# A change to a kernel

A Trainium2 kernel in Tile. Each change is traced through the code before it is run; then its result is given, and at the end why.

## The inputs

The reference program's inputs, by name, type and shape:

~~~text
x: float32 [16, 256, 256]
ctx_1024: float32 [16, 256, 256]
L0_xattn_gamma_media: float32 [256]
L0_xattn_beta_media: float32 [256]
L0_xattn_gamma_lat: float32 [256]
L0_xattn_beta_lat: float32 [256]
L0_xattn_Wq: float32 [256, 1024]
L0_xattn_bq: float32 [1024]
L0_xattn_Wkv: float32 [256, 2048]
L0_xattn_bkv: float32 [2048]
L0_xattn_Wo: float32 [1024, 256]
L0_xattn_bo: float32 [256]
L0_ffn_W1: float32 [1024, 256]
L0_ffn_b1: float32 [1024]
L0_ffn_W2: float32 [256, 1024]
L0_ffn_b2: float32 [256]
L0_ffn_scale: float32 []
L1_xattn_Wq_w: float32 [256, 256]
L1_xattn_Wq_b: float32 [256]
L1_xattn_Wk_w: float32 [256, 256]
L1_xattn_Wk_b: float32 [256]
L1_xattn_Wv_w: float32 [256, 256]
L1_xattn_Wv_b: float32 [256]
L1_ffn_Wg: float32 [8, 256, 256]
L1_ffn_Wu: float32 [8, 256, 256]
L1_ffn_Wd: float32 [8, 256, 256]
L1_ffn_Wr: float32 [256, 8]
L1_ffn_temperature: float32 [1]
~~~

## The kernel

This version passes the check below. Parts that the changes do not touch are left out, as marked.

~~~python
import math
from contextlib import ExitStack
import numpy as np
import concourse.bass as bass
import concourse.tile as tile
from concourse import mybir
from concourse._compat import with_exitstack
from concourse.bass import ts
from concourse.masks import make_identity
F32 = mybir.dt.float32
U32 = mybir.dt.uint32
I32 = mybir.dt.int32
AF = mybir.ActivationFunctionType
ALU = mybir.AluOpType
AX = mybir.AxisListType
P = 128
EPS = 1e-5
GOLDEN_CENTER = 1.0 / math.e
GOLDEN_LOWER = float(np.float32(0.5 - math.log(4.0 / 3.0)))
Z_LOWER = math.log(GOLDEN_LOWER / (1.0 - GOLDEN_LOWER))
@with_exitstack
def xattn_ffn_kernel(
# ... lines 23 to 31 left out
):
    nc = tc.nc
    B, S, D = x.shape
    INNER = Wq.shape[1]
    DH = 128
    H = INNER // DH
    HID = W1.shape[0]
    E = Wg.shape[0]
    I = Wg.shape[2]
    DC = D // P
    TC = S // P
    HC = HID // P
    IC = I // P
    J = 2 * S
    JC = J // P
    NT = B * TC
    QB = 32
    QP = P // QB
    QS0 = DH ** -0.5
    QS1 = 1.0 / math.sqrt(D)
    const = ctx.enter_context(tc.tile_pool(name="const", bufs=1))
    keep = ctx.enter_context(tc.tile_pool(name="keep", bufs=1))
    small = ctx.enter_context(tc.tile_pool(name="small", bufs=4))
    wk = ctx.enter_context(tc.tile_pool(name="work_c", bufs=1))
    psum = ctx.enter_context(tc.tile_pool(name="psum", bufs=2, space=bass.MemoryType.PSUM))
    dram = ctx.enter_context(tc.tile_pool(name="dram", bufs=3, space=bass.MemoryType.DRAM))
    def mm_tile(n, name):
        return psum.tile([P, n], F32, tag="mm", bufs=6, name=name, padded_shape=[P, 512])
    DONE = object()
# ... lines 61 to 63 left out
    def mm(out, lhsT, rhs, **kw):
        nc.tensor.matmul(out, lhsT, rhs, **kw)
        Clock.pe += max(0.38, 1.667e-3 * math.prod(out.shape[1:]))
    def turned(out, in_, identity):
        nc.tensor.transpose(out, in_, identity)
        Clock.pe += 0.11
    class Job:
        def __init__(self, units):
            self.units, self.ready, self.done = units, 0.0, False
        def unit(self):
            wait = next(self.units, DONE)
            if wait is DONE:
                self.done = True
            else:
                self.ready = Clock.pe + (wait or 0.0)
    line = []
    def apart(ins, group, others=()):
        for g in (group, *others):
            tc.declare_no_dep(
                ins.ins, group=g, reason="rows of one group go to different places"
            )
        tc.add_to_no_dep_group(group, ins.ins)
        nc.gpsimd.nop()
    def gap(least=0.8, stand=0.0):
        t = Clock.pe
        while Clock.pe - t < least:
            line[:] = [j for j in line if not j.done]
            if not line:
                return
            job = next((j for j in line if j.ready <= Clock.pe), None)
            if job is None:
                soon = min(j.ready for j in line)
                if soon > Clock.pe + stand:
                    return
                Clock.pe = soon
                continue
            job.unit()
        line[:] = [j for j in line if not j.done]
    ctx.enter_context(tc.manual_schedule())
    ident = const.tile([P, P], F32, name="ident")
    make_identity(nc, ident)
    mhalf = const.tile([P, TC], F32, name="mhalf")
    nc.gpsimd.memset(mhalf, -0.5)
    c_off = const.tile([P, 1], F32, name="c_off")
    nc.gpsimd.memset(c_off, 0.5 - GOLDEN_CENTER)
    before = const.tile([P, E, E], F32, name="before")
    nc.gpsimd.memset(before, 1.0)
    nc.gpsimd.affine_select(
        out=before, in_=before, compare_op=ALU.is_gt, fill=0.0,
        base=0, pattern=[[1, E], [-1, E]], channel_multiplier=0,
    )
    ones = const.tile([P, P], F32, name="ones")
    nc.gpsimd.memset(ones, 1.0)
    below = const.tile([P, P], F32, name="below")
    nc.gpsimd.memset(below, 1.0)
    nc.gpsimd.affine_select(
        out=below, in_=below, compare_op=ALU.is_gt, fill=0.0,
        base=0, pattern=[[1, P]], channel_multiplier=-1,
    )
    PARTS = (10, 6)
    NTOKS = [n * S for n in PARTS]
    CAPS = [n // 2 for n in NTOKS]
    number = const.tile([P, NT], F32, name="number")
    from_end = const.tile([P, NT], F32, name="from_end")
    next_slot = const.tile([P, 2, E], F32, name="next_slot")
    limit = const.tile([P, 2, E], F32, name="limit")
    def numbers(to, pattern, base, by_row):
        nc.gpsimd.iota(
            to, pattern=pattern, base=base, channel_multiplier=by_row,
            allow_small_or_imprecise_dtypes=True,
        )
# ... lines 135 to 145 left out
    N_FIRST = 6
    cvecs, at = [], {}
    def load_vectors(part, engine):
        n_rows = sum(v.shape[0] // P for _, v in part)
        k = len(cvecs)
        rows = wk.tile(
            [n_rows, P], F32, tag=("yp", "q1T")[k], name=f"rows_{k}",
            padded_shape=[n_rows, (D, DC * S)[k]],
        )
        cvecs.append(const.tile([P, n_rows], F32, name=f"cvec_{k}"))
        r = 0
        for key, v in part:
            n = v.shape[0] // P
            engine.dma_start(rows[r : r + n, :], v.rearrange("(n p) -> n p", p=P))
            at[key] = (k, r)
            r += n
        return rows
    def turn_vectors(k, rows):
        n_rows = cvecs[k].shape[1]
        vec_ps = mm_tile(P, f"vec_ps_{k}")
        turned(vec_ps[:, :n_rows], rows, ident[:n_rows, :n_rows])
        nc.vector.tensor_copy(cvecs[k], vec_ps[:, :n_rows])
    def col(key, i):
        k, r = at[key]
        return cvecs[k][:, r + i : r + i + 1]
    bq_s = const.tile([P, H], F32, name="bq_s")
    def row_everywhere(v, name):
        t = const.tile([P, v.shape[0]], F32, name=name)
        nc.sync.dma_start(t, v.partition_broadcast(P))
        return t
    W1T = keep.tile([P, DC, HID], F32, name="W1T")
    W2T = keep.tile([P, HC, D], F32, name="W2T")
    M1 = keep.tile([P, DC, D], F32, name="M1")
    u1 = keep.tile([P, DC], F32, name="u1")
    g1 = keep.tile([P, D], F32, name="g1")
    g0 = keep.tile([P, 1], F32, name="g0")
    WvT = keep.tile([P, DC, D], F32, name="WvT")
    Wr_sb = keep.tile([P, DC, E], F32, name="Wr_sb")
    ROW = D + E + 1
    slots_d = [
        dram.tile([E * n, ROW], F32, tag=f"slots_d{k}", bufs=1, name=f"slots_d_{k}")
# ... lines 187 to 189 left out
    def ln_stats(src, tag):
        st = small.tile([P, TC, 6], F32, tag=f"st{tag}", bufs=2, name=f"st_{tag}")
        mv = small.tile([P, TC, 2], F32, tag=f"mv{tag}", bufs=2, name=f"mv_{tag}")
        for c in range(TC):
            nc.vector.bn_stats(st[:, c, :], src[:, c, :])
            nc.vector.bn_aggr(mv[:, c, :], st[:, c, :])
        return mv
    def ln_rstd(mv, tag):
        rs = small.tile([P, TC], F32, tag=f"rs{tag}", bufs=2, name=f"rs_{tag}")
        nc.gpsimd.tensor_scalar(rs, mv[:, :, 1], EPS, None, ALU.add)
        nc.gpsimd.tensor_tensor(rs, rs, mhalf, ALU.pow)
        return rs
    def ln_apply(dst, src, mv, rs):
        for c in range(TC):
            nc.vector.tensor_scalar(
                dst[:, c, :], src[:, c, :], mv[:, c, 0:1], rs[:, c : c + 1],
                ALU.subtract, ALU.mult,
            )
    def tr_tile(name):
        return mm_tile(4 * P, name).rearrange("p (a t) -> p a t", t=P)
    def transposed(src, name):
        t = tr_tile(name)
        for d in range(DC):
            for c in range(TC):
                turned(t[:, d * TC + c, :], src[:, c, ts(d, P)], ident)
        return t.rearrange("p (d c) t -> p d (c t)", d=DC)
    def to_blocks(pool, src, C, tag, bufs, name, most=None):
        tb = pool.tile(
            [P, C * D], F32, tag=tag, bufs=bufs, name=name, padded_shape=[P, most or C * D]
        )
        tb = tb.rearrange("p (m d c s) -> p m d c s", m=QP, d=DC, c=C)
        for c in range(C):
            nc.vector.transpose(
                tb.rearrange("p m d c s -> p d m c s")[:, :, :, c, :],
                src[:, c, 0:D].rearrange("p (d m r) -> p d m r", d=DC, m=QP),
            )
        hop = dram.tile([P, QP, DC * C * QB], F32, tag=f"{tag}{C}", name=f"hop_{name}")
        nc.sync.dma_start(hop, tb.rearrange("p m d c s -> p m (d c s)"))
        return hop
    def from_blocks(dst, hop):
        from_ = hop.rearrange("(a r) m f -> m r a f", r=QB)
        for m in range(QP):
            nc.sync.dma_start(dst[ts(m, QB)].rearrange("r a d c s -> r a (d c s)"), from_[m])
    def in_order(t):
        return t.rearrange("p a d c s -> p d c a s")
    SENT, LANDED = 6.5, 7.5
    def plus_row(x_b, row):
        nc.gpsimd.tensor_tensor(
            x_b, x_b, row.unsqueeze(1).to_broadcast([P, TC, D]), ALU.add
        )
    def advance(gen):
        return gen is not None and next(gen, DONE) is not DONE
    def drain(gen):
        while advance(gen):
            pass
    HG = H // 2
    NI = HID // D
    NA = D // NI
    behind_exp, behind_fetch = [], []
    lasting = {}
    def chain(b, A, behind):
        x_b, outT, cT = A.xs[b], A.outT[b], A.ctxT[b]
        def stats(c, tag, mv):
            st = small.tile([P, 6], F32, tag=f"st{tag}", bufs=2, name=f"st_{tag}_{b}_{c}")
            nc.vector.bn_stats(st, x_b[:, c, :])
            nc.vector.bn_aggr(mv[:, c, :], st)
        def mv_tile(tag):
            return small.tile([P, TC, 2], F32, tag=f"mv{tag}", bufs=2, name=f"mv_{tag}_{b}")
        hopped = b < B - 2
        def raw_tile(tag, name):
            return wk.tile([P, QP, DC, TC, QB], F32, tag=tag, name=name)
        def turned_tile(src, tag, name):
            t = wk.tile([P, DC, S], F32, tag=tag, bufs=1, name=name)
            nc.scalar.copy(t, transposed(src, f"{name}_p"))
            return t
        mv = mv_tile("b")
        for c in range(TC):
            px = mm_tile(D, f"px_{b}_{c}")
            for h in range(H):
                mm(px, outT[h][:, ts(c, P)], A.Wo[:, h, :], start=(h == 0), stop=(h == H - 1))
                if h == H // 2 - 1:
                    yield
            nc.vector.tensor_tensor(x_b[:, c, :], px, x_b[:, c, :], ALU.add)
            stats(c, "b", mv)
            if c < TC - 1:
                yield
        A.projected.add(b)
        rs = ln_rstd(mv, "b")
        yield 2.5
        while behind is not None and b - 1 not in A.fed:
            yield 0.4
        y = wk.tile([P, TC, D], F32, tag="y", name=f"yb_{b}")
        ln_apply(y, x_b, mv, rs)
        yp = wk.tile([32, NI, NA], F32, tag="yp", name=f"yp_{b}")
        nc.vector.tensor_copy(yp, y[0:32, 0, :].rearrange("p (a c) -> p c a", c=NI))
        if hopped:
            hop = to_blocks(wk, y, TC, "tbc", 1, f"yb_{b}_b")
        ev_d = dram.tile([2 * NI, D], F32, tag="ev_d", name=f"ev_d_{b}")
        nc.sync.dma_start(ev_d[0:NI, :], y[1 : 2 * NI : 2, 0, :])
        nc.sync.dma_start(
            ev_d[NI : 2 * NI, :], yp[1 + 2 * NI : 4 * NI : 2, :, :].rearrange("p c a -> p (c a)")
        )
        ev = wk.tile([P, 2 * NI, D], F32, tag="ev", name=f"ev_{b}")
        landed = []
        def rows_everywhere(half):
            nc.sync.dma_start(
                ev[:, ts(half, NI)].rearrange("p n d -> p (n d)"),
                ev_d[ts(half, NI)].rearrange("n d -> (n d)").partition_broadcast(P),
            )
            landed.append(Clock.pe + 8.0)
        behind_fetch.extend([lambda: rows_everywhere(0), lambda: rows_everywhere(1)])
        plus_row(x_b, lasting["b2"])
        if hopped:
            yield SENT
            yTb = raw_tile("yT", f"ybT_{b}")
            from_blocks(yTb, hop)
            yT, latents = in_order(yTb), yTb[:, 0, :, 0, :]
            there = Clock.pe + LANDED
        else:
            yield 2.2
            yT = latents = turned_tile(y, "yT", f"ybT_{b}")
            there = Clock.pe + 2.5
        while not landed:
            yield 0.2
        yield max(landed[0], there) - Clock.pe
        while behind is not None and b - 1 not in A.fed_forward:
            yield 0.4
        od = wk.tile([P, DC, 2 * NI], F32, tag="od", name=f"od_{b}")
        nc.vector.tensor_scalar(
            od, latents[:, :, 2 : 2 + 4 * NI : 2], lasting["scale"], None, ALU.mult
        )
        W1e = wk.tile([P, DC, NI, D], F32, tag="W1e", name=f"W1e_{b}")
        W2e = wk.tile([P, NI, DC, D], F32, tag="W2e", name=f"W2e_{b}")
        def w1_rows(i):
            for d in range(DC):
                nc.vector.scalar_tensor_tensor(
                    W1e[:, d, i, :], ev[:, i, :], od[:, d, i : i + 1], W1T[:, d, ts(i, D)],
                    ALU.mult, ALU.add,
                )
        def w2_block(c):
            for d in range(DC):
                nc.gpsimd.tensor_tensor(
                    W2e[:, c, d, :].rearrange("p (i a) -> p i a", i=NI),
                    ev[:, NI : 2 * NI, c * NA : (c + 1) * NA],
                    od[:, d, NI : 2 * NI].unsqueeze(2).to_broadcast([P, NI, NA]),
                    ALU.mult,
                )
        def w2_add(c):
            nc.vector.tensor_tensor(
                W2e[:, c].rearrange("p d o -> p (d o)"), W2e[:, c].rearrange("p d o -> p (d o)"),
                W2T[:, DC * c : DC * (c + 1), :].rearrange("p d o -> p (d o)"), ALU.add,
            )
        w1_rows(0)
        w1_rows(1)
        yield 6.0
        hT = wk.tile([P, HC, S], F32, tag="hT", name=f"hT_{b}")
        for k in range(HC):
            ph = mm_tile(S, f"ph_{b}_{k}")
            for d in range(DC):
                mm(
                    ph, W1e[:, d].rearrange("p i a -> p (i a)")[:, ts(k, P)], yT[:, d],
                    start=(d == 0), stop=(d == DC - 1),
                )
            nc.vector.tensor_scalar(hT[:, k, :], ph, col("b1", k), None, ALU.add)
            if k % 2 == 1:
                i = k // 2
                if i + 2 < NI:
                    w1_rows(i + 2)
                yield 1.0
        A.fed.add(b)
        done = []
        def gelu():
            flat_h = hT.rearrange("p k t -> p (k t)")
            nc.scalar.activation(flat_h, flat_h, AF.Gelu)
            done.append(Clock.pe + 6.8)
            Clock.act_free = Clock.pe + 8.1
        behind_exp.append(gelu)
        while len(landed) < 2:
            yield 0.2
        yield landed[1] - Clock.pe
        for c in range(NI):
            w2_block(c)
            yield 1.7
            w2_add(c)
# ... lines 374 to 378 left out
        for c in range(TC):
            pf = mm_tile(D, f"pf_{b}_{c}")
            for k in range(HC):
                mm(pf, hT[:, k, ts(c, P)], W2r[:, k, :], start=(k == 0), stop=(k == HC - 1))
                if k == HC // 2 - 1:
                    yield
            nc.vector.tensor_tensor(x_b[:, c, :], pf, x_b[:, c, :], ALU.add)
            stats(c, "q", mv)
            if c < TC - 1:
                yield
        A.fed_forward.add(b)
        rs = ln_rstd(mv, "q")
        yield 2.5
        while behind is not None and not behind.done:
            yield 0.4
        y = wk.tile([P, TC, D], F32, tag="y", name=f"yc_{b}")
        ln_apply(y, x_b, mv, rs)
        plus_row(x_b, lasting["bv1"])
        if hopped:
            hop = to_blocks(wk, y, TC, "tbc", 1, f"yc_{b}_b")
        pr = wk.tile([P, TC, S], F32, tag="pr1", name=f"pr1_{b}")
        rc = small.tile([P, TC], F32, tag="rc", bufs=2, name=f"rc_{b}")
        sent = Clock.pe + SENT
        yield
        v1 = wk.tile([P, TC, D], F32, tag="v1", name=f"v1_{b}")
        for m in range(TC):
            pv = mm_tile(D, f"pv1_{b}_{m}")
            for d in range(DC):
                mm(pv, cT[:, d, ts(m, P)], WvT[:, d, :], start=(d == 0), stop=(d == DC - 1))
            evict(v1[:, m, :], pv, None, None)
            yield
        if hopped:
            yield sent - Clock.pe
            yTc = raw_tile("raw_c", f"ycT_{b}")
            from_blocks(yTc, hop)
            there, yTc = Clock.pe + LANDED + 1.5, in_order(yTc)
        else:
            yTc = turned_tile(y, "raw_c", f"ycT_{b}")
            there = Clock.pe + 2.5
        for c in range(TC):
            nc.vector.tensor_tensor_reduce(
                out=pr[:, c, :], in0=y[:, c, :], in1=g1, op0=ALU.mult, op1=ALU.add,
                scale=1.0, scalar=g0, accum_out=rc[:, c : c + 1],
            )
        yield there - Clock.pe
        q1T = wk.tile([P, DC, S], F32, tag="q1T", name=f"q1T_{b}")
# ... lines 425 to 433 left out
        sums = []
        for c in range(TC):
            sc = mm_tile(S, f"sc1_{b}_{c}")
            for m in range(DC):
                mm(sc, q1T[:, m, ts(c, P)], cT[:, m, :], start=(m == 0), stop=(m == DC - 1))
            nm = small.tile([P, 1], F32, tag="nm1", name=f"nm1_{b}_{c}")
            nc.vector.tensor_reduce(nm, sc, AX.X, ALU.max)
            nc.vector.tensor_tensor(nm, nm, rc[:, c : c + 1], ALU.add)
            nc.vector.tensor_tensor(nm, rc[:, c : c + 1], nm, ALU.subtract)
            sm = small.tile([P, 1], F32, tag="sm1", name=f"sm1_{b}_{c}")
            nc.scalar.activation(pr[:, c, :], sc, AF.Exp, bias=nm, accum_out=sm)
            sums.append(sm)
        yield 3.0
        if hopped:
            hop = to_blocks(wk, pr, TC, "tbc", 1, f"pr1_{b}_b")
            yield SENT
            raw = raw_tile("raw_c", f"pr1T_{b}")
            from_blocks(raw, hop)
            yield LANDED
            pT = wk.tile([P, TC, S], F32, tag="pT1", bufs=1, name=f"pT1_{b}")
            for m in range(TC):
                evict(pT[:, m, :], in_order(raw)[:, m], None, None)
            yield 4.0
        else:
            pT = turned_tile(pr, "pT1", f"pT1_{b}")
            yield 2.5
        mv = mv_tile("d")
        for c in range(TC):
            ri = small.tile([P, 1], F32, tag="ri1", name=f"ri1_{b}_{c}")
            nc.vector.reciprocal(ri, sums[c])
            po = mm_tile(D, f"po1_{b}_{c}")
            for m in range(TC):
                mm(po, pT[:, m, ts(c, P)], v1[:, m, :], start=(m == 0), stop=(m == TC - 1))
            nc.vector.scalar_tensor_tensor(
                x_b[:, c, :], po, ri, x_b[:, c, :], ALU.mult, ALU.add
            )
            stats(c, "d", mv)
        rs = ln_rstd(mv, "d")
        nc.sync.dma_start(out[b].rearrange("(c p) d -> p c d", p=P), x_b)
        yield 2.8 if b < B - 1 else 6.0
        while b >= 2 and not A.tails[b - 2].done:
            yield 0.4
        row = A.row[b] = wk.tile([P, TC, ROW], F32, tag="row", bufs=2, name=f"row_{b}")
        ln_apply(row[:, :, 0:D], x_b, mv, rs)
        nc.vector.tensor_copy(row[:, :, D + E], number[:, b * TC : (b + 1) * TC])
        if hopped:
            hop = to_blocks(wk, row, TC, "tbc", 1, f"yd_{b}_b")
            yield SENT
            raw = raw_tile("raw_c", f"ydT_{b}")
            from_blocks(raw, hop)
            yield LANDED
            ydT = wk.tile([P, DC, S], F32, tag="q1T", name=f"ydT_{b}")
            for d in range(DC):
                evict(ydT[:, d, :], in_order(raw)[:, d], None, None)
            yield 4.0
        else:
            yield 1.4
            ydT = turned_tile(row, "q1T", f"ydT_{b}")
            yield 1.6
        while b >= 1 and b - 1 not in A.weighed:
            yield 0.4
        pl = mm_tile(TC * E, f"pl_{b}")
# ... lines 496 to 501 left out
        A.z[b] = wk.tile([P, TC, E], F32, tag="z", name=f"z_{b}")
# ... lines 503 to 505 left out
    def route(b, A, mine):
        while not mine.done or (b >= 1 and not A.tails[b - 1].done):
            yield 0.4
        part = 0 if b < PARTS[0] else 1
        row = A.row[b]
        def flat(a):
            return a.rearrange("p t e -> p (t e)")
        def tmp(name, shape=(P, TC, E), dt=F32):
            return small.tile(list(shape), dt, tag=name, bufs=1, name=f"{name}_{b}")
# ... lines 515 to 532 left out
        ahead, same = tmp("ahead", full), tmp("same", full)
# ... lines 534 to 546 left out
        def normalize(a, asum, to):
            nc.vector.tensor_scalar(asum, asum, 1e-8, None, ALU.max)
            nc.vector.reciprocal(asum, asum)
            nc.vector.tensor_tensor(
                to, a, asum.unsqueeze(2).to_broadcast([P, TC, E]), ALU.mult
            )
# ... lines 553 to 562 left out
        normalize(wt, wsum, wt)
        nc.vector.tensor_copy(row[:, :, D : D + E], wt)
        serves, rest = tmp("serves"), tmp("rest")
        nc.vector.tensor_scalar(flat(serves), flat(wt), 0.0, None, ALU.is_gt)
        nc.vector.tensor_scalar(flat(rest), flat(wt), 0.0, None, ALU.is_le)
        yield 12.0 if b < B - 2 else 4.0
        pn = mm_tile(2 * TC * E, f"pn_{b}")
        mm(pn[:, 0 : TC * E], below, flat(serves), start=True, stop=True)
        mm(pn[:, TC * E : 2 * TC * E], ones, flat(serves), start=True, stop=True)
        slot = tmp("slot")
# ... lines 573 to 584 left out
        for c in range(TC):
            for e in range(E):
                ins = nc.gpsimd.indirect_dma_start(
                    out=slots_d[part],
                    out_offset=bass.IndirectOffsetOnAxis(ap=at_slot[:, c, e : e + 1], axis=0),
                    in_=row[:, c, :], in_offset=None,
                )
                apart(ins, f"slots_{part}")
                if e % 2 == 1:
                    yield 2.6 if b < B - 2 else 5.2
    roll = ctx.enter_context(tc.tile_pool(name="roll", bufs=1))
    class A:
        xs, ctxT, outT, cin, kvT, v = {}, {}, {}, {}, {}, {}
        row, z = {}, {}
        projected, fed, fed_forward, weighed = set(), set(), set(), set()
        tails = {}
    with ExitStack() as sh, ExitStack() as sa, ExitStack() as sf:
        wh = sh.enter_context(tc.tile_pool(name="work_a", bufs=2))
        wi = sa.enter_context(tc.tile_pool(name="work_i", bufs=2))
        wf = sf.enter_context(tc.tile_pool(name="work_f", bufs=2, side="right"))
        Wq_sb = wi.tile([P, DC, INNER], F32, bufs=1, name="Wq_sb")
        Wk_sb = wi.tile([P, DC, INNER], F32, bufs=1, name="Wk_sb")
        Wv_sb = wi.tile([P, DC, INNER], F32, bufs=1, name="Wv_sb")
        Wo_sb = wh.tile([P, H, D], F32, bufs=1, name="Wo_sb")
        A.Wo = Wo_sb
        Wq_r = Wq.rearrange("(c p) f -> p c f", p=P)
        Wkv_r = Wkv.rearrange("(c p) f -> p c f", p=P)
        HF = INNER // 2
        def load_in(b):
            A.cin[b] = wf.tile([P, TC, D], F32, tag="cin", name=f"cin_{b}")
            nc.sync.dma_start(A.cin[b], ctx_1024[b].rearrange("(c p) d -> p c d", p=P))
            A.xs[b] = roll.tile([P, TC, D], F32, tag="x", bufs=4, name=f"x_{b}")
            nc.sync.dma_start(A.xs[b], x[b].rearrange("(c p) d -> p c d", p=P))
        def inputs(b):
            cin, x_b = A.cin[b], A.xs[b]
            mc = ln_stats(cin, "c")
            rc = ln_rstd(mc, "c")
            if b > 0:
                hop_c = to_blocks(wf, cin, TC, "tbx", 1, f"cin_{b}")
            yield
            mx = ln_stats(x_b, "x")
            v2 = small.tile([P, TC], F32, tag="v2", name=f"v2_{b}")
            nc.gpsimd.tensor_scalar(
                v2, mx[:, :, 1], 1.0 + EPS, EPS * EPS, ALU.mult, ALU.add
            )
            nc.gpsimd.tensor_tensor(v2, v2, mhalf, ALU.pow)
            cn = wf.tile([P, TC, D], F32, tag="cn", name=f"cn_{b}")
            ln_apply(cn, cin, mc, rc)
            A.ctxT[b] = roll.tile([P, DC, S], F32, tag="ctxT", bufs=3, name=f"ctxT_{b}")
            if b > 0:
                raws = [
                    wf.tile([P, QP, DC, TC, QB], F32, tag="raw", bufs=3, name=f"raw_{k}_{b}")
                    for k in range(3)
                ]
                from_blocks(raws[2], hop_c)
                hop_n = to_blocks(wf, cn, TC, "tbx", 1, f"cn_{b}")
            yield
            xn = wf.tile([P, TC, D], F32, tag="cn", name=f"xn_{b}")
            ln_apply(xn, x_b, mx, v2)
            plus_row(x_b, bo_bc)
            kvT = A.kvT[b] = wi.tile([P, DC, J], F32, tag="kvT", name=f"kvT_{b}")
            def scaled(src, d, at_, beta, gamma):
                nc.scalar.activation(
                    kvT[:, d, at_ : at_ + S], src, AF.Identity, bias=col(beta, d),
                    scale=col(gamma, d),
                )
            if b == 0:
                for src, at_, beta, gamma in ((cn, 0, "bm", "gm"), (xn, S, "bl", "gl")):
                    tp = transposed(src, f"{src.name}_T")
                    for d in range(DC):
                        scaled(tp[:, d, :], d, at_, beta, gamma)
                    yield
                tp = transposed(cin, f"cinT_{b}")
                nc.vector.tensor_copy(A.ctxT[b], tp)
                return
            from_blocks(raws[0], hop_n)
            hop_x = to_blocks(wf, xn, TC, "tbx", 1, f"xn_{b}")
            yield
            from_blocks(raws[1], hop_x)
            for k, (at_, beta, gamma) in enumerate(((0, "bm", "gm"), (S, "bl", "gl"))):
                for d in range(DC):
                    scaled(in_order(raws[k])[:, d], d, at_, beta, gamma)
                if k == 1:
                    for d in range(DC):
                        nc.scalar.copy(A.ctxT[b][:, d, :], in_order(raws[2])[:, d])
                yield
        def evict(out, src, bias, scale):
            if Clock.pe >= Clock.act_free:
                if bias is None:
                    nc.scalar.copy(out, src)
                else:
                    nc.scalar.activation(out, src, AF.Identity, bias=bias, scale=scale)
            elif bias is None:
                nc.vector.tensor_copy(out, src)
            else:
                nc.vector.tensor_scalar(out, src, scale, bias, ALU.mult, ALU.add)
        def values(b, g):
            kvT = A.kvT[b]
            v = A.v[b, g] = wh.tile([P, JC, HG * DH], F32, tag="v", name=f"v_{b}_{g}")
            for j in range(JC):
                pv = mm_tile(HG * DH, f"pv_{b}_{g}_{j}")
                for d in range(DC):
                    mm(
                        pv, kvT[:, d, ts(j, P)], Wv_sb[:, d, ts(g, HG * DH)],
                        start=(d == 0), stop=(d == DC - 1),
                    )
                evict(v[:, j, :], pv, None, None)
                yield
        heads = {}
        def s0q(n):
            b, h = divmod(n, H)
            kvT = A.kvT[b]
            pq = mm_tile(S, f"pq_{b}_{h}")
            for d in range(DC):
                mm(
                    pq, Wq_sb[:, d, ts(h, DH)], kvT[:, d, S:J], start=(d == 0), stop=(d == DC - 1)
                )
            qT = wi.tile([P, S], F32, tag="qT", name=f"qT_{b}_{h}")
            evict(qT, pq, bq_s[:, h : h + 1], QS0)
            heads[n] = [qT]
        def s0k(n):
# ... lines 706 to 712 left out
            kT = wi.tile([P, J], F32, tag="kT", name=f"kT_{b}_{h}")
# ... lines 714 to 716 left out
            )
            heads[n].append(kT)
        def s1(n):
            b, h = divmod(n, H)
            qT, kT = heads[n]
            rows_ = []
            for c in range(TC):
                sc = psum.tile([P, J], F32, tag="sc", name=f"sc_{b}_{h}_{c}")
                mm(sc, qT[:, ts(c, P)], kT, start=True, stop=True)
                nm = small.tile([P, 1], F32, tag="nm", name=f"nm_{b}_{h}_{c}")
                nc.vector.tensor_reduce(nm, sc, AX.X, ALU.max, negate=True)
                rows_.append((sc, nm))
            heads[n] = []
            for c, (sc, nm) in enumerate(rows_):
                pr = wh.tile([P, J], F32, tag="pr", bufs=4, name=f"pr_{b}_{h}_{c}")
                sm = small.tile([P, 1], F32, tag="sm", name=f"sm_{b}_{h}_{c}")
                nc.scalar.activation(pr, sc, AF.Exp, bias=nm, accum_out=sm)
                heads[n].append((pr, sm))
        def s1_scale(n):
            b, h = divmod(n, H)
            for c, (pr, sm) in enumerate(heads[n]):
                ri = small.tile([P, 1], F32, tag="ri", name=f"ri_{b}_{h}_{c}")
                nc.vector.reciprocal(ri, sm)
                nc.gpsimd.tensor_scalar(pr, pr, ri, 1.0, ALU.mult, ALU.mult)
        def s2(n):
            b, h = divmod(n, H)
            tb = wh.tile([P, QP, TC, P], F32, tag="tb", bufs=1, name=f"tb_{b}_{h}")
            for c in range(TC):
                nc.vector.transpose(
                    tb[:, :, c, :], heads[n][c][0].rearrange("p (m f) -> p m f", m=QP)
                )
            hop = dram.tile([P, QP, TC * P], F32, tag="hop", bufs=3, name=f"hop_{b}_{h}")
            nc.sync.dma_start(hop, tb.rearrange("p m c f -> p m (c f)"))
            heads[n] = hop
        def s2_fetch(n):
            b, h = divmod(n, H)
            pT = wh.tile([P, QP, TC, P], F32, tag="pT", name=f"pT_{b}_{h}")
            from_ = heads[n].rearrange("(a r) m f -> m r a f", r=QB)
            for m in range(QP):
                nc.sync.dma_start(pT[ts(m, QB)].rearrange("r a c f -> r a (c f)"), from_[m])
            heads[n] = pT
        def s3(n):
            b, h = divmod(n, H)
            pT, v = heads.pop(n), A.v[b, h // HG]
            o = wh.tile([P, S], F32, tag="outT", bufs=H + H // 2, name=f"outT_{b}_{h}")
            A.outT.setdefault(b, []).append(o)
            po = mm_tile(S, f"po_{b}_{h}")
            for j in range(JC):
# ... lines 765 to 770 left out
        def load_turn(W, rchunks, cchunks, tag):
            nat = wk.tile([P, rchunks, cchunks * P], F32, tag=tag, name=f"nat_{W.name}")
            nc.sync.dma_start(nat, W.rearrange("(r p) c -> p r c", p=P))
            return nat
        def turn(W, nat, Wt, rchunks, cchunks):
            blocks = [(c, r) for c in range(cchunks) for r in range(rchunks)]
            to = Wt.rearrange("p c r -> p (c r)")
            for k in range(0, len(blocks), 4):
                tp = tr_tile(f"turn_{W.name}_{k}")
                for n, (c, r) in enumerate(blocks[k : k + 4]):
                    turned(tp[:, n, :], nat[:, r, ts(c, P)], ident)
                nc.vector.tensor_copy(to[:, ts(k // 4, 4 * P)], tp.rearrange("p a t -> p (a t)"))
                yield
        def load_fold():
            nq = wk.tile([P, DC, D], F32, tag="y", name="nat_q")
            nk = wk.tile([P, DC, D], F32, tag="yT", name="nat_k")
            nc.sync.dma_start(nq, Wq_w.rearrange("(r p) c -> p r c", p=P))
            nc.sync.dma_start(nk, Wk_w.rearrange("(r p) c -> p r c", p=P))
            return nq, nk
        def fold(nq, nk):
# ... lines 791 to 805 left out
            bkr = wk.tile([P, DC, P], F32, tag="pr1", name="bk_rep", padded_shape=[P, TC, S])
# ... lines 807 to 809 left out
            for m in range(DC):
                mm(
                    pu[:, DC : DC + 1], bkr[:, m, :], col("bq1", m),
                    start=(m == 0), stop=(m == DC - 1),
                )
            nc.vector.tensor_scalar(u1, pu[:, 0:DC], QS1, None, ALU.mult)
            nc.vector.tensor_scalar(g0, pu[:, DC : DC + 1], QS1, None, ALU.mult)
            pg = mm_tile(D, "g1")
            for m in range(DC):
                mm(
                    pg, bkr[:, m, :], nq[:, m, :], start=(m == 0), stop=(m == DC - 1)
                )
            nc.vector.tensor_scalar(g1, pg, QS1, None, ALU.mult)
            yield
        load_in(0)
        first_rows = load_vectors(vec_rows[:N_FIRST], nc.scalar)
        warm = small.tile([P, 1], F32, tag="warm", bufs=1, name="warm")
        nc.scalar.activation(warm, c_off, AF.Exp)
        nc.sync.dma_start(Wq_sb[:, :, 0:HF], Wq_r[:, :, 0:HF])
        nc.sync.dma_start(Wk_sb[:, :, 0:HF], Wkv_r[:, :, 0:HF])
        nc.sync.dma_start(Wv_sb[:, :, 0:HF], Wkv_r[:, :, INNER : INNER + HF])
        bo_bc = row_everywhere(bo, "bo_bc")
        last_rows = load_vectors(vec_rows[N_FIRST:], nc.sync)
        load_in(1)
        starting = inputs(0)
        for _ in range(2):
            advance(starting)
        turn_vectors(0, first_rows)
        nc.vector.tensor_scalar_mul(
            bq_s, cvecs[0][:, at["bq"][1] : at["bq"][1] + H], QS0
        )
        drain(starting)
        nat_W1 = load_turn(W1, HC, DC, "W1e")
        nc.sync.dma_start(Wv_sb[:, :, HF:INNER], Wkv_r[:, :, INNER + HF : 2 * INNER])
        nc.sync.dma_start(Wq_sb[:, :, HF:INNER], Wq_r[:, :, HF:INNER])
        nc.sync.dma_start(Wk_sb[:, :, HF:INNER], Wkv_r[:, :, HF:INNER])
        nats = {"W1": nat_W1}
        def load_late(h):
# ... lines 848 to 861 left out
        def all_turns():
            yield from turn(W1, nats["W1"], W1T, HC, DC)
            yield from turn(W2, nats["W2"], W2T, DC, HC)
            yield from turn(Wv_w, nats["Wv"], WvT, DC, DC)
            yield from fold(*nats["qk"])
        s0q(0)
        s0k(0)
        drain(values(0, 0))
        turn_vectors(1, last_rows)
        filling = {}
        def bulk(b, h):
            if h == 0:
                if b == 0:
                    filling["turns"] = all_turns()
                filling["in"] = inputs(b + 1) if b + 1 < B else None
            if h == 3:
                filling["v1"] = values(b, 1)
            if h == 6:
                filling["v0"] = values(b + 1, 0) if b + 1 < B else None
            if b == 0:
                load_late(h)
                for _ in range(2):
                    advance(filling["turns"])
            if 3 <= h <= 5:
                advance(filling["v1"])
            if 1 <= h <= 5:
                advance(filling["in"])
            if h == 7 and b + 2 < B:
                load_in(b + 2)
            if h >= 5:
                late = filling["v1"] if h == 5 else filling["v0"]
                if h >= 6:
                    advance(late)
                yield
                advance(late)
            yield
        NS = B * H
        def add_chain(b, behind):
            job = Job(chain(b, A, behind))
            A.tails[b] = Job(route(b, A, job))
            line.extend([job, A.tails[b]])
            return job
        TG = 4
        NG = TG * P
        class D_:
            w, wk, more = {}, None, None
        def open_front():
            D_.front = ctx.enter_context(tc.tile_pool(name="front_d", bufs=2, side="right"))
        def open_last_layer():
            D_.wk = ctx.enter_context(tc.tile_pool(name="work_d", bufs=2, side="right"))
        def open_rest():
            D_.more = ctx.enter_context(tc.tile_pool(name="weights_d", bufs=1))
        def load_expert(e):
            k = len(D_.w)
            pool = D_.front if k == 0 else D_.wk if k == 1 else D_.more
            w = D_.w[e] = pool.tile([P, 3, DC, D], F32, bufs=1, name=f"wx_{e}")
            nc.sync.dma_start(w[:, 0], Wg[e].rearrange("(c p) i -> p c i", p=P))
            nc.sync.dma_start(w[:, 1], Wu[e].rearrange("(c p) i -> p c i", p=P))
            nc.sync.dma_start(w[:, 2], Wd[e].rearrange("(c p) d -> p c d", p=P))
        class G:
            def __init__(self, part, e, t0, tiles, more):
                self.part, self.e, self.tiles = part, e, tiles
                self.name = f"{part}_{e}_{t0}"
                self.first = e * NTOKS[part] + t0 * P
            def load(self):
                self.rows = D_.front.tile(
                    [P, self.tiles, ROW], F32, tag="rows", name=f"rows_{self.name}",
                    padded_shape=[P, TG, ROW],
                )
                nc.sync.dma_start(
                    self.rows,
                    slots_d[self.part][self.first : self.first + self.tiles * P, :].rearrange(
                        "(t p) f -> p t f", p=P
                    ),
                )
            def take(self):
                T = self.tiles
                yT = D_.wk.tile(
# ... lines 940 to 943 left out
                self.at = D_.wk.tile([P, TG], U32, tag="at", bufs=6, name=f"at_{self.name}")
                nc.vector.tensor_copy(self.at[:, 0:T], self.rows[:, :, D + E])
                self.wt = D_.wk.tile([P, TG], F32, tag="wt", bufs=6, name=f"wt_{self.name}")
# ... lines 947 to 949 left out
            def turn_rows(self, d):
                if d == 0:
                    self.take()
                tp = tr_tile(f"rowsT_{self.name}_{d}")
                for t in range(self.tiles):
                    turned(tp[:, t, :], self.rows[:, t, ts(d, P)], ident)
                evict(
                    in_order(self.yT)[:, d],
                    tp[:, 0 : self.tiles, :].rearrange("p t (a s) -> p t a s", s=QB), None, None,
                )
            def send_rows(self):
                self.hop = to_blocks(D_.wk, self.rows, self.tiles, "tbd", 1, f"rows_{self.name}_b", TG * D)
            def fetch_rows(self):
                self.take()
                from_blocks(self.yT, self.hop)
            def gate(self, i):
                n = self.tiles * P
                w = D_.w[self.e]
                if i == 0:
                    self.hT = D_.wk.tile(
# ... lines 970 to 978 left out
                self.sg = D_.wk.tile(
# ... lines 980 to 982 left out
            def up(self, i):
                w, sg = D_.w[self.e], self.sg
                pu = mm_tile(self.tiles * P, f"pu_{self.name}_{i}")
                for d in range(DC):
                    mm(
                        pu, w[:, 1, d, ts(i, P)], in_order(self.yT)[:, d],
                        start=(d == 0), stop=(d == DC - 1),
                    )
                nc.vector.scalar_tensor_tensor(sg, sg, 1.0, self.pg, ALU.add, ALU.mult)
                nc.vector.tensor_tensor(self.hT[:, i, :], sg, pu, ALU.mult)
            def down(self, t):
# ... lines 994 to 1002 left out
                o = D_.wk.tile([P, D], F32, tag="o", bufs=9, name=f"o_{self.name}_{t}")
                nc.vector.tensor_scalar(o, pd, self.wt[:, t : t + 1], None, ALU.mult)
                ins = nc.gpsimd.indirect_dma_start(
                    out=out_rows[0 : sum(NTOKS[: self.part + 1]), :],
                    out_offset=bass.IndirectOffsetOnAxis(ap=self.at[:, t : t + 1], axis=0),
# ... lines 1008 to 1012 left out
        def experts(groups, ready=None):
# ... lines 1014 to 1024 left out
            for n, g in enumerate(groups):
                if n == 0:
                    groups[2].load()
                if n + 3 < len(groups):
                    while ready is not None and not ready(groups[n + 3]):
                        yield 0.4
                for i in range(IC):
# ... lines 1032 to 1037 left out
                    if n + 2 < len(groups):
                        if i == 0:
                            groups[n + 2].send_rows()
                        else:
                            groups[n + 2].fetch_rows()
                    if i == 0 and n + 3 < len(groups):
                        groups[n + 3].load()
                    if late is not None:
# ... lines 1046 to 1048 left out
                ahead = groups[min(n + 3, len(groups) - 1)].e
                if ahead not in D_.w and (len(D_.w) < 2 or D_.more is not None):
                    load_expert(ahead)
                if n + 2 < len(groups) and groups[n + 2].e not in D_.w:
                    while D_.more is None:
                        yield 0.4
# ... lines 1055 to 1058 left out
        def groups(part, more, sizes, experts_=range(E)):
            gs = []
            for e in experts_:
                t = CAPS[part] // P if more else 0
                for k in sizes:
                    gs.append(G(part, e, t, k, more))
                    t += k
                assert t == NTOKS[part] // P if more else t == CAPS[part] // P
            return gs
        first = groups(0, "", (4, 3, 3))
# ... lines 1069 to 1073 left out
        for n in range(NS + 2):
            b, h = divmod(n, H)
            if h == 2 and b > 0:
                last = add_chain(b - 1, last)
            more = bulk(b, h) if n < NS else None
            if n < NS:
                s1(n)
            if n == NS - 4:
                sf.close()
                open_front()
                rest = Job(experts(
                    lists,
                    lambda g: g.part == 0 or B - 1 in A.tails and A.tails[B - 1].done,
                ))
                line.append(rest)
            if n == NS - 1:
                sa.close()
                open_last_layer()
            while behind_exp:
                behind_exp.pop()()
            stand, least = (2.0, 2.6) if n >= NS - 1 else (0.0, 0.8)
            gap(least, stand)
            if n < NS:
                s1_scale(n)
            if 1 <= n <= NS:
                s2_fetch(n - 1)
            if behind_fetch:
                behind_fetch.pop(0)()
            if n + 1 < NS:
                s0q(n + 1)
            gap(least, stand)
            if n + 1 < NS:
                s0k(n + 1)
            gap(least, stand)
            advance(more)
            gap(least, stand)
            advance(more)
            gap(least, stand)
            if n >= 2:
                s3(n - 2)
            gap(least, stand)
            if n < NS:
                s2(n)
        line.remove(rest)
        last = add_chain(B - 1, last)
        line.append(rest)
        while line:
            for late in (behind_exp, behind_fetch):
                while late:
                    late.pop(0)()
            if D_.more is None and B - 1 in A.projected:
                sh.close()
                open_rest()
            gap(stand=1e9)
        more_d = keep.tile([P, 2, E], F32, name="more_d")
        most = keep.tile([P, 1], F32, name="most")
        beyond = keep.tile([P, 1], I32, name="beyond")
# ... lines 1131 to 1133 left out
        some = nc.values_load(beyond[0:1, 0:1], min_val=0, max_val=1)
        with tc.If(some > 0):
            drain(experts(groups(0, "+", (4, 3, 3)) + groups(1, "+", (3, 3))))
_INS = [
# ... lines 1138 to 1145 left out
_OUTS = [((16, 256, 256), "float32")]
def kernel(**inputs):
# ... lines 1148 to 1154 left out
    for name in _INS:
        a = _np.ascontiguousarray(inputs[name])
        if a.ndim == 0:
            a = a.reshape(1)
        arrays[f"in_{name}_dram"] = a
        args.append(nc.dram_tensor(f"in_{name}_dram", a.shape, _mybir.dt.from_np(a.dtype), kind="ExternalInput").ap())
    for i, (shape, dtype) in enumerate(_OUTS):
        dt = _mybir.dt.from_np(_np.dtype(dtype))
        args.append(nc.dram_tensor(f"out_{i}_dram", shape, dt, kind="ExternalOutput").ap())
# ... lines 1164 to 1169 left out
~~~

## The check

Each version is built for the chip and then run in the instruction-level simulator with its race detector on. The run must end, and the outputs must be finite and agree with the reference within bounds. A version can fail by a data race, a semaphore race, a deadlock, NaN or inf, wrong values, a read of memory that it has not written, or a refusal by the build. The simulator fills memory that was never written with NaN and refuses most reads of bytes that still belong to an earlier tile. Tile gives a tile its slot at its first write; tiles of one tag take their slots in the order in which the code first writes them, while other ready work may be reordered; a deadlock over slots is found when the kernel is built.

## Change 1, to the kernel above

~~~diff
--- before.py
+++ after.py
@@ -297,7 +297,7 @@
                 ev_d[ts(half, NI)].rearrange("n d -> (n d)").partition_broadcast(P),
             )
             landed.append(Clock.pe + 8.0)
-        behind_fetch.extend([lambda: rows_everywhere(0), lambda: rows_everywhere(1)])
+        behind_fetch.append(lambda: rows_everywhere(0))
         plus_row(x_b, lasting["b2"])
         if hopped:
             yield SENT
@@ -328,7 +328,7 @@
                 )
         def w2_block(c):
             for d in range(DC):
-                nc.gpsimd.tensor_tensor(
+                (nc.gpsimd if hopped else nc.vector).tensor_tensor(
                     W2e[:, c, d, :].rearrange("p (i a) -> p i a", i=NI),
                     ev[:, NI : 2 * NI, c * NA : (c + 1) * NA],
                     od[:, d, NI : 2 * NI].unsqueeze(2).to_broadcast([P, NI, NA]),
@@ -356,6 +356,8 @@
                 if i + 2 < NI:
                     w1_rows(i + 2)
                 yield 1.0
+                if i == 0:
+                    behind_fetch.append(lambda: rows_everywhere(1))
         A.fed.add(b)
         done = []
         def gelu():
@@ -449,7 +451,7 @@
             yield SENT
             raw = raw_tile("raw_c", f"pr1T_{b}")
             from_blocks(raw, hop)
-            yield LANDED
+            yield LANDED + 3.0
             pT = wk.tile([P, TC, S], F32, tag="pT1", bufs=1, name=f"pT1_{b}")
             for m in range(TC):
                 evict(pT[:, m, :], in_order(raw)[:, m], None, None)
@@ -610,18 +612,20 @@
         Wq_r = Wq.rearrange("(c p) f -> p c f", p=P)
         Wkv_r = Wkv.rearrange("(c p) f -> p c f", p=P)
         HF = INNER // 2
-        def load_in(b):
+        def load_context(b):
             A.cin[b] = wf.tile([P, TC, D], F32, tag="cin", name=f"cin_{b}")
             nc.sync.dma_start(A.cin[b], ctx_1024[b].rearrange("(c p) d -> p c d", p=P))
+        def load_in(b):
             A.xs[b] = roll.tile([P, TC, D], F32, tag="x", bufs=4, name=f"x_{b}")
             nc.sync.dma_start(A.xs[b], x[b].rearrange("(c p) d -> p c d", p=P))
         def inputs(b):
-            cin, x_b = A.cin[b], A.xs[b]
+            cin = A.cin[b]
             mc = ln_stats(cin, "c")
             rc = ln_rstd(mc, "c")
             if b > 0:
                 hop_c = to_blocks(wf, cin, TC, "tbx", 1, f"cin_{b}")
             yield
+            x_b = A.xs[b]
             mx = ln_stats(x_b, "x")
             v2 = small.tile([P, TC], F32, tag="v2", name=f"v2_{b}")
             nc.gpsimd.tensor_scalar(
@@ -821,6 +825,7 @@
                 )
             nc.vector.tensor_scalar(g1, pg, QS1, None, ALU.mult)
             yield
+        load_context(0)
         load_in(0)
         first_rows = load_vectors(vec_rows[:N_FIRST], nc.scalar)
         warm = small.tile([P, 1], F32, tag="warm", bufs=1, name="warm")
@@ -830,6 +835,7 @@
         nc.sync.dma_start(Wv_sb[:, :, 0:HF], Wkv_r[:, :, INNER : INNER + HF])
         bo_bc = row_everywhere(bo, "bo_bc")
         last_rows = load_vectors(vec_rows[N_FIRST:], nc.sync)
+        load_context(1)
         load_in(1)
         starting = inputs(0)
         for _ in range(2):
@@ -873,7 +879,7 @@
             if h == 0:
                 if b == 0:
                     filling["turns"] = all_turns()
-                filling["in"] = inputs(b + 1) if b + 1 < B else None
+                    filling["in"] = inputs(b + 1)
             if h == 3:
                 filling["v1"] = values(b, 1)
             if h == 6:
@@ -884,10 +890,14 @@
                     advance(filling["turns"])
             if 3 <= h <= 5:
                 advance(filling["v1"])
-            if 1 <= h <= 5:
-                advance(filling["in"])
+            if h == 6 and b + 2 < B:
+                load_context(b + 2)
             if h == 7 and b + 2 < B:
                 load_in(b + 2)
+            if h == 7:
+                filling["in"] = inputs(b + 2) if b + 2 < B else None
+            if h == 7 or h <= 3 or b == 0 and h == 4:
+                advance(filling["in"])
             if h >= 5:
                 late = filling["v1"] if h == 5 else filling["v0"]
                 if h >= 6:
@@ -1091,7 +1101,7 @@
                 open_last_layer()
             while behind_exp:
                 behind_exp.pop()()
-            stand, least = (2.0, 2.6) if n >= NS - 1 else (0.0, 0.8)
+            stand, least = (2.0, 1.5) if n >= NS - 1 else (0.0, 0.8)
             gap(least, stand)
             if n < NS:
                 s1_scale(n)
~~~

### Trace

1. The hunks in the diff's order.
 - `behind_fetch`: only `rows_everywhere(0)` is queued at first (tile `ev`, DRAM `ev_d`).
 - `w2_block`: the engine becomes VectorE when not `hopped` (`W2e`, `ev`, `od`).
 - `hT` loop: `rows_everywhere(1)` is queued after the yield of `i == 0`.
 - `yield LANDED + 3.0` before `pT1`.
 - `load_in` is split into `load_context` (`cin`, 2 slots) and `load_in` (`x`, 4 slots); `inputs` reads `A.xs[b]` after its first yield.
 - Prologue: `load_context(0)` and `load_context(1)` are added.
 - `bulk`: `inputs(b + 2)` is created at h = 7, with new advance conditions (`kvT`, `ctxT`, `raw`, `cn`, `tbx`).
 - Last heads: `least` goes from 2.6 to 1.5.

2. Does each `inputs` generator still finish? For b > 0 it yields five times: after `hop_c`, after `hop_n`, after `hop_x`, and once for each of k = 0 and k = 1. `inputs(1)` is made at (0,0) and advanced at h = 0, 1, 2, 3 and, through `b == 0 and h == 4`, at h = 4: five. `inputs(2)` is made at (0,7), advanced there and at (1,0) to (1,3): five. The last, `inputs(15)`, is made at (13,7) and ends at (14,3). At (14,7) the entry is None, and `gen is not None and ...` accepts it. The fifth advance holds the k = 1 half of `kvT` and the `ctxT` copies, so nothing is dropped. In `bulk(0, 7)` the replacement comes after `inputs(1)` has done all its work at h = 4.

3. Are the names present before they are read? `load_context(b + 2)` runs at h = 6 and the first advance at h = 7, so `A.cin[b]` exists. `x_b = A.xs[b]` runs on the second advance at (b+1,0), after `load_in(b + 2)` at (b,7). In the prologue `load_context(0); load_in(0)` precede `starting = inputs(0)`, and the pair for 1 precedes `bulk(0, 0)`. The vectors for `col` and `bo_bc` are also emitted before the main loop.

4. Slots of `work_f`. `cin_{b+2}` at (b,6) takes the slot of `cin_b`, whose last reader was in the earlier `inputs(b)`, finished at (b-1,3), for b = 1 at (0,4). `cn` has two slots: `cn_{b+2}` and `xn_{b+2}` are written at (b+1,0) and (b+1,1), after both tiles of `inputs(b+1)` were consumed by (b,3). The three `raw` tiles are likewise read out by (b,3), for b = 0 by (0,4). `tbx` has one slot, and each `to_blocks` emits the DMA that drains it in the same call. `sf.close()` comes at n = 124, that is (15,4); the pool's last use is at (14,3). No slot is held by unemitted work here.

5. `kvT` has two slots. `kvT_{b+2}` is first written on the fourth advance, at (b+1,2), and needs `kvT_b` free. Its last readers are `values(b, 1)`, advanced at h = 3, 4, 5 and again late at 5 (JC = 4 blocks), and `s0q`/`s0k` for (b,7), emitted at n of (b,6). All precede (b,7). The new tile is complete at (b+1,3), before `values(b+2, 0)` at (b+1,6).

6. `ctxT` has three slots: is chain(b-1) past its last read when `ctxT_{b+2}` is written? The copy moves from (b+1,5) to (b+1,3). The old holder is `ctxT_{b-1}`, last read by `mm(sc, q1T[...], cT[:, m, :])` in chain(b-1), which was added at (b,2). If that matmul were not yet emitted, the ScalarE copy would wait on later PE work, a likely cycle.

7. The available clock. A head costs s1 1.71, s0q 0.85, s0k 1.71, s3 1.71, about 6.0. From (b,2) to the third gap of (b+1,3) is about 9.5 heads, about 57, plus eight `values` blocks at 1.71, about 14. Chain(b-1) itself adds three blocks of 6.8 (taking HID as 1024) and three of 1.7, about 25.6. The next chain's out projection, started at (b+1,2), adds up to 6.8. The total is about 103 to 106.

8. The time needed to reach `sc1`. Projection in four gaps, about 10; wait 2.5, 13; `SENT`, 20; `there`, about 28, or `landed[0]` near 30; 6.0 after `w1_rows`, about 36; four hT units with 1.0 waits, about 48. The second fetch is queued near 39, taken by the next head and landed at 51 to 56. `w2` brings it to about 64, `pf` to 74, statistics to 77, `v1` and `SENT` to 84, `LANDED + 1.5` to 94, and `q1T` to about 97. The estimate is about 98 against 103 to 106. The margin is positive but small; the omitted lines after `w2_add` and around `q1T` hide a wait or two. Steady state gives a similar figure because the older chain's work lengthens the heads as well. The added `3.0` lies after `sc1` and does not enter this sum.

9. `x` has four slots. `load_in(b + 2)` stays at (b,7); it needs chain(b-2), added at (b-1,2), to have emitted its output DMA and `row`. From about 98: 3, 6.5, 10.5, 4 and 2.8 with gap rounding give about 131. The span is about 13.5 heads, about 106 with `values`, and with two chains' matmuls about 150. This keeps room even with the extra 3.0.

10. The split fetch. `rows_everywhere(1)` is queued before `A.fed.add(b)`, and chain b+1 cannot queue its half 0 until b is in `A.fed`, so the list keeps the order. `w1_rows` reads only `ev[:, i, :]` with i < NI, half 0; `w2_block` reads half 1 after `while len(landed) < 2`. Does `ev_{b+1}` come before chain b's `w2_block`? Chain b+1 asks at about 13 after a start some 90 later, while `w2` ends near 64. After the main loop `late.pop(0)()` empties the list on each pass, and the 0.2 polls advance `Clock.pe` until `gap` returns, so no endless poll arises.

11. Tag `y`: `yc_b` is last read near 84 to 94, and `yb_{b+1}` is written near 103. The `y` slot is therefore not requested before its readers are emitted, again by a modest margin.

12. VectorE `tensor_tensor` in `w2_block`: all three operands are SBUF tiles starting at partition 0, fp32, with a multiply. The cross-quadrant hang that the Trainium skill describes on its VectorE page needs inputs starting in different quadrants; these share one. `w2_add` follows as a tracked dependency.

13. Tail. `least` 1.5 for n ≥ 127 only lowers the work per gap. `sa.close()` follows `s1(127)`, so the last `qT` and `kT` uses are emitted. `sh.close()` still waits for `B - 1 in A.projected`. No condition counts on the larger gap.

14. Weighing: every data path closes, and the only live risk is a slot deadlock over `ctxT` from the two-head advance. The riskiest new access is the `ctxT` copy at (b+1,3); it is closed by the `sc1` matmuls reading `cT`, estimated as emitted a few clock units earlier. The forecast is a pass, with a deadlock as the main alternative.

Verdict before the run: it passes the check (chance of passing: 66 in 100).

### Result

The version deadlocked.

~~~text
DeadlockException: Deadlock detected!
Tile ctxT_4_2181 (needed by I-2527, InstTensorCopy from kernel.py::673) is waiting for a slot of tag 'ctxT' of pool 'roll' (bufs=3); all of that tag's slots are held by ctxT_1_372, ctxT_2_860, ctxT_3_1477.
If the tiles on a line above must be live at the same time, raise bufs= for their tag or give some of them another tag.
  line 1174, in kernel: with _tile.TileContext(nc) as tc:
~~~

## Trying a fix

Step 6 named this fault. `ctxT_4` asks for a fourth slot at (3,3), while `ctxT_1`, the oldest of three holders, still awaits chain(1)'s `sc1` matmuls. Only that copy must come later; `kvT` may stay early. A fourth slot would cost SBUF.

~~~diff
--- before.py
+++ after.py
@@ -670,4 +670,5 @@
                     scaled(in_order(raws[k])[:, d], d, at_, beta, gamma)
                 if k == 1:
+                    yield
                     for d in range(DC):
                         nc.scalar.copy(A.ctxT[b][:, d, :], in_order(raws[2])[:, d])
@@ -897,5 +898,5 @@
             if h == 7:
                 filling["in"] = inputs(b + 2) if b + 2 < B else None
-            if h == 7 or h <= 3 or b == 0 and h == 4:
+            if h >= 6 or h <= 3 or b == 0 and h == 4:
                 advance(filling["in"])
             if h >= 5:
~~~

The copy becomes a sixth step at h = 6, three heads later than in the failing version and one later than originally. It still precedes the next `raw` writes, the new generator at h = 7 and `sf.close()`. No space is added. The slower chains may expose a second wait, over `y` or `x`, whose margins are modest; a pass is more likely than that. Chance of passing: 70 in 100.

The patched version passed the check.

The run confirms that a later copy ends the deadlock with three slots; the patched version was not run on a chip. The patch cures the fault. It gives up the early `ctxT` copy and holds `raws[2]` longer, while `kvT` stays early. "three heads later" is two for `inputs(1)`, from (0,4) to (0,6). "Only that copy must come later" holds for three slots; raising `bufs=3` is another place to mend.

## Why change 1 failed

The deciding rule is the slot rule given under the check: a tile's first write waits for a free slot, and tiles of one tag are first written in code order. Under `tc.manual_schedule()` a first write emitted ahead of the oldest holder's last reads can therefore wait on work behind it. Before the change, the copy at h = 5 left chain(1) two more heads to emit those reads.

On a chip. The build stops while the instructions are being ordered, so no program exists and nothing reaches a chip.

The trace in hindsight. Step 6 asked the right question and named the right pair of tiles. Steps 7 and 8 closed it wrongly, with "about 98 against 103 to 106". Recounted, 9 heads plus `s1`, `s0q` and `s0k` give about 58, nine `values` blocks 15.4 and chain(1) 25.6: about 99. The next chain's 6.8 raises it to about 106.

Against 98, that leaves a margin of about 1 to 8, where one head alone costs about 6.0, while step 8 itself noted hidden waits. "Steady state gives a similar figure" was assumed. Yet `job = next((j for j in line if j.ready <= Clock.pe), None)` serves the oldest ready job, and one 1.7 unit spends a 0.8 gap, so chain(0) can delay chain(1). No run measured that delay. Step 8 also left out the printed waits on the chain behind, among them `while behind is not None and not behind.done:` before `yc`; chain(1) has these waits and chain(0) does not, though how long they held it is not shown.

Step 14 repeated the closure. The trace found no second fault, and the patched version, which passed, showed none.

To carry over. When a change moves a tile's first write earlier under a hand-written schedule, count its tag's slots against the last read of the oldest holder as emitted with older jobs also competing for the gaps. A clock margin of about one loop step, with waits unseen, does not close the question.
